# A change to a kernel

A Trainium2 kernel in raw Bass. Each change is traced through the code before it is run; then its result is given, and at the end why.

## The inputs

From the reference program:

~~~python
kernel_name = 'mk_gnn_resnorm_d1_gnn_r64_1c26e5'
_drawn_inputs = setup_inputs
def setup_inputs(seed: int=0):
    np.random.seed(seed)
    _w = jnp.asarray
    def _rec_inputs():
        import jax
        import jax.numpy as jnp
        _gk = jax.random.key(seed)
        x = -0.0005121 + 1.001 * jax.random.normal(jax.random.fold_in(_gk, 1), (50000, 64), jnp.float32)
        src = jax.random.randint(jax.random.fold_in(_gk, 2), (25000,), 0, 50000, jnp.int32)
        dst = jax.random.randint(jax.random.fold_in(_gk, 3), (25000,), 0, 50000, jnp.int32)
        _o = jnp.argsort(dst, stable=True)
        src = src[_o]
        dst = dst[_o]
        edge_attr_64 = -9.77346e-05 + 0.999888 * jax.random.normal(jax.random.fold_in(_gk, 12), (25000, 64), jnp.float32)
        return (x, src, dst, edge_attr_64)
    x, src, dst, edge_attr_64 = _rec_inputs()
    def _L0_gnn_setup():
        import jax, jax.numpy as jnp
        import numpy as np
        N_NODES = 50000
        key = jax.random.key(seed)
        ks = jax.random.split(key, 8)
        d = 64
        n_edges = 12500
        h = 256
        in_dim = 3 * d
        return {'node_feat': jax.random.normal(ks[0], (N_NODES, d), dtype=jnp.float32), 'edge_feat': jax.random.normal(ks[1], (n_edges, d), dtype=jnp.float32), 'senders': jax.random.randint(ks[2], (n_edges,), 0, N_NODES, dtype=jnp.int32), 'receivers': jax.random.randint(ks[3], (n_edges,), 0, N_NODES, dtype=jnp.int32), 'W1': jax.random.normal(ks[4], (in_dim, h), dtype=jnp.float32) * (1.0 / np.sqrt(in_dim)), 'b1': jnp.zeros((h,), dtype=jnp.float32), 'W2': jax.random.normal(ks[5], (h, d), dtype=jnp.float32) * (1.0 / np.sqrt(h)), 'b2': jnp.zeros((d,), dtype=jnp.float32)}
    _L0_gnn_all = _L0_gnn_setup()
    _L0_gnn_in = {k: v for k, v in _L0_gnn_all.items() if k in ('W1', 'b1', 'W2', 'b2')}
    del _L0_gnn_all
    return {'x': x, 'src': src, 'dst': dst, 'edge_attr_64': edge_attr_64, 'L0_gnn_W1': _L0_gnn_in['W1'], 'L0_gnn_b1': _L0_gnn_in['b1'], 'L0_gnn_W2': _L0_gnn_in['W2'], 'L0_gnn_b2': _L0_gnn_in['b2']}
def setup_inputs(seed=0):
    import zlib
    import numpy as np
    out = dict(_drawn_inputs(seed))
    spreads = {'L0_gnn_b1': (0.0, 0.1), 'L0_gnn_b2': (0.0, 0.1)}
    factors = {}
    for name, (base, spread) in spreads.items():
        noise = np.random.default_rng([zlib.crc32(name.encode()), seed]).standard_normal(out[name].shape)
        drawn = base * np.exp(spread * noise) if base else spread * noise
        out[name] = jnp.asarray(drawn.astype(out[name].dtype))
    for name, factor in factors.items():
        out[name] = (out[name] * factor).astype(out[name].dtype)
    return out
~~~

## The kernel

This version passes the check below. Parts that the changes do not touch are left out, as marked.

~~~python
import concourse.bass as bass
from concourse import mybir
from contextlib import ExitStack
ALU = mybir.AluOpType
ACT = mybir.ActivationFunctionType
F32 = mybir.dt.float32
F16 = mybir.dt.float16
I32 = mybir.dt.int32
AX_X = mybir.AxisListType.X
P = 128
D = 64
H = 256
N_NODES = 50000
N_EDGES = 25000
MACRO = 4 * P
MACROS = 98
N_PAD = MACROS * MACRO
BINS = N_PAD // P
ET = -(-N_EDGES // P)
E_PAD = ET * P
ROW = D + 2
TRASH = N_PAD
EPS = 1e-5
STEP = 14
PAIRS = STEP // 2
STEPS = ET // STEP
BC = BINS // 4
LOAD_PARTS = 4
PART = ET // LOAD_PARTS
ZERO_PARTS = 8
FULL = 1 << 17
def gnn_kernel(nc, x, x_cols, src, dst, dst_next, edge, w1, b1, w2, b2, out):
    in_rows = nc.dram_tensor("in_rows", [N_PAD + P, ROW], F32)
    out_rows = nc.dram_tensor("out_rows", [N_PAD + P, ROW], F32)
    tables = [out_rows, in_rows]
    with ExitStack() as ctx:
        def sb(name, shape, dt=F32):
            return ctx.enter_context(nc.sbuf_tensor(name, shape, dt))
        def psum(name, shape, dt=F32):
            return ctx.enter_context(nc.psum_tensor(name, shape, dt))
        def sem(name):
            return ctx.enter_context(nc.semaphore(name))
# ... lines 43 to 51 left out
        packed = sb("packed", [P, ET, ROW])
        ends_i = sb("ends_i", [P, 3, ET], I32)
        bins_i = sb("bins_i", [P, 3, ET], I32)
        ends = sb("ends", [P, 3, ET])
# ... lines 56 to 59 left out
        before = sb("before", [P, P], F16)
# ... lines 61 to 64 left out
        rank = sb("rank", [P, STEP])
        over = sb("over", [P, STEP])
# ... lines 67 to 70 left out
        tile_first = sb("tile_first", [P, BINS])
# ... lines 72 to 74 left out
        next_below = sb("next_below", [P, BINS])
        row_hot = sb("row_hot", [P, BINS])
# ... lines 77 to 79 left out
        worst = sb("worst", [P, 3])
        worst_wide = sb("worst_wide", [P, P])
        first_edge = sb("first_edge", [1, BINS + 1])
        sizes = sb("sizes", [1, BINS])
        verdict = sb("verdict", [1, 3])
        unfit = sb("unfit", [1, 1], I32)
        window_start = sb("window_start", [1, BINS], I32)
        init = sb("init", [P, BINS // 4, ROW])
        edge_part = [init[:].rearrange("p c d -> p (c d)")[:, n * PART * D:(n + 1) * PART * D] for n in range(2)]
        zeros = sb("zeros", [P, BINS // ZERO_PARTS, ROW])
        trash_row = sb("trash_row", [P, 1])
        idx_wide = [sb(f"idx_wide{j}", [P, P]) for j in range(2)]
        same = [sb(f"same{j}", [P, P]) for j in range(2)]
        junk = sb("junk", [P, P])
        dup = [sb(f"dup{j}", [P, 4]) for j in range(2)]
        row_index = [sb(f"row_index{j}", [P, 1], I32) for j in range(2)]
        stage = [sb(f"stage{j}", [P, ROW]) for j in range(2)]
        x_t = [sb(f"x_t{b}", [P, 4, D]) for b in range(2)]
        rows_t = [[sb(f"rows_t{j}{b}", [P, 4, ROW]) for b in range(2)] for j in range(2)]
# ... lines 99 to 118 left out
        ps_agg = [psum(f"ps_agg{b}", [P, MACRO]) for b in range(2)]
        ps_hid = [psum(f"ps_hid{b}", [P, 2, MACRO]) for b in range(2)]
        ps_yT = psum("ps_yT", [P, MACRO])
        ps_y = psum("ps_y", [P, 4, P])
        ps_rank = [ps_yT, ps_y[:].rearrange("p j n -> p (j n)")]
        weights_in = sem("weights_in")
        ends_in = sem("ends_in")
        edges_in = [sem(f"edges_in{n}") for n in range(LOAD_PARTS)]
        zeros_made = sem("zeros_made")
        out_zeroed = sem("out_zeroed")
        packed_ready = sem("packed_ready")
        edges_packed = sem("edges_packed")
        in_stored = sem("in_stored")
        prep_chain = sem("prep_chain")
        triangles = sem("triangles")
        hot_made = sem("hot_made")
        ranked = sem("ranked")
        pair_counted = sem("pair_counted")
        rank_read = sem("rank_read")
        slot_chain = sem("slot_chain")
        slots_made = sem("slots_made")
        rows_hot = sem("rows_hot")
# ... lines 141 to 185 left out
        stored = [sem(f"stored{b}") for b in range(2)]
        INIT = 5 * 16
        HALF = MACROS // 2
        block = ctx.enter_context(nc.Block())
        @block.sync
        def _(sp):
            for k, e in enumerate((src, dst, dst_next)):
                sp.dma_start(ends_i[:, k, :], e.rearrange("(p t) -> p t", p=P)).then_inc(ends_in, 16)
            edge_parts = edge.rearrange("(p t) d -> p (t d)", p=P)
            for n in range(LOAD_PARTS):
                if n >= 2:
                    sp.wait_ge(edges_packed, n - 1)
                sp.dma_start(edge_part[n % 2], edge_parts[:, n * PART * D:(n + 1) * PART * D]).then_inc(edges_in[n], 16)
            sp.dma_start(w_agg[:], w1[0:P, :]).then_inc(weights_in, 16)
            for half in range(2):
                sp.dma_start(w_x[half * D:(half + 1) * D, :], w1[P:P + D, :]).then_inc(weights_in, 16)
            sp.dma_start(w_2[:], w2.rearrange("(c p) d -> p c d", p=P)).then_inc(weights_in, 16)
            with nc.allow_non_contiguous_dma(reason="256 values"):
                sp.dma_start(b_1[:], b1.rearrange("(c p) -> p c", p=P)).then_inc(weights_in, 16)
            sp.dma_start(b_2[:], b2.rearrange("(o d) -> o d", o=1).to_broadcast([P, D])).then_inc(weights_in, 16)
            sp.wait_ge(packed_ready, 2)
            sp.wait_ge(edges_packed, LOAD_PARTS)
            sp.wait_ge(out_zeroed, ZERO_PARTS * 16)
            sp.dma_start(in_rows[0:E_PAD, :].rearrange("(p t) d -> p (t d)", p=P), packed[:].rearrange("p t d -> p (t d)")).then_inc(in_stored, 16)
            sp.wait_ge(in_stored, 16)
            sp.wait_ge(unfit_ready, 1)
            with sp.If(sp.value_load(unfit[0:1, 0:1], min_val=0, max_val=1) > 0):
                sp.wait_ge(tables_ready, 1)
                sp.sem_inc(in_rows_new, 1)
            def load_in_rows(k, b):
                m = k * 2 + b
                starts = nc.values_load_multi_w_load_instructions(window_start[0:1, bass.ds(m * 4, 4)], engines=(mybir.EngineType.SP,), min_val=0, max_val=N_PAD - P)[1]
                for j in range(4):
                    sp.dma_start(rows_t[1][b][:, j, :], in_rows[bass.ds(starts[j], P), :]).then_inc(rows_in[b], 16)
            def load_out_rows(k, b):
                m = k * 2 + b
                sp.dma_start(rows_t[0][b][:], out_rows[bass.ds(m * MACRO, MACRO), :].rearrange("(j p) d -> p j d", p=P)).then_inc(rows_in[b], 16)
            def load_rows(k, b):
                m = k * 2 + b
                sp.wait_ge(agg_ready, m - 1)
                sp.wait_ge(hot_ready, m * 2 - 2)
                load_out_rows(k, b)
                load_in_rows(k, b)
            def load_x(k, b, first=False):
                m = k * 2 + b
                if not first:
                    sp.wait_ge(hid_ready, m - 1)
                    sp.wait_ge(xb_ready, m - 1)
                sp.dma_start(x_T[b][:], x_cols[:, bass.ds(m * (MACRO // 2), MACRO // 2)]).then_inc(x_in[b], 16)
                sp.dma_start(x_t[b][:], x[bass.ds(m * MACRO, MACRO), :].rearrange("(j p) d -> p j d", p=P)).then_inc(x_in[b], 16)
            load_in_rows(0, 0)
            load_in_rows(0, 1)
            load_x(0, 0, True)
            load_x(0, 1, True)
            sp.wait_ge(tables_ready, 1)
            load_out_rows(0, 0)
            load_out_rows(0, 1)
# ... lines 243 to 252 left out
        def _(pool):
# ... lines 254 to 257 left out
            nc.gpsimd.memset(ones[:], 1.0).then_inc(triangles, 1)
            nc.gpsimd.iota(tile_first[:], [[P, BINS]], base=0, channel_multiplier=0, allow_small_or_imprecise_dtypes=True).then_inc(triangles, 1)
            nc.gpsimd.iota(tile_first_col[:], [[BC * P, 4]], base=0, channel_multiplier=P, allow_small_or_imprecise_dtypes=True).then_inc(triangles, 1)
            nc.gpsimd.memset(row_length[:], float(ET)).then_inc(triangles, 1)
            nc.gpsimd.memset(one_col[:], 1.0).then_inc(triangles, 1)
            nc.gpsimd.iota(bin_iota[:], [[1, BINS]], base=0, channel_multiplier=0, allow_small_or_imprecise_dtypes=True).then_inc(triangles, 1)
            pool.wait_ge(init_made, 4)
            nc.gpsimd.affine_select(out=before[:], in_=before[:], compare_op=ALU.is_gt, fill=0.0, base=0, pattern=[[1, P]], channel_multiplier=-1).then_inc(triangles, 1)
            nc.gpsimd.affine_select(out=not_before[:], in_=not_before[:], compare_op=ALU.is_ge, fill=0.0, base=0, pattern=[[-1, P]], channel_multiplier=1).then_inc(triangles, 1)
            nc.gpsimd.affine_select(out=ident[:], in_=ident[:], compare_op=ALU.not_equal, fill=1.0, base=0, pattern=[[-1, P]], channel_multiplier=1).then_inc(consts, 1)
            nc.gpsimd.affine_select(out=earlier[:], in_=earlier[:], compare_op=ALU.is_gt, fill=0.0, base=0, pattern=[[-1, P]], channel_multiplier=1).then_inc(consts, 1)
            nc.gpsimd.memset(eps[:], EPS).then_inc(consts, 1)
            nc.gpsimd.memset(stage[0][:], 0.0).then_inc(consts, 1)
# ... lines 271 to 274 left out
            nc.gpsimd.iota(trash_row[:], [[0, 1]], base=TRASH, channel_multiplier=1, allow_small_or_imprecise_dtypes=True).then_inc(consts, 1)
            def scatter(u, i):
                t = u * STEP + i
                pool.wait_ge(staged, t + 1)
                pool.wait_ge(slot_made, t + 1)
                pool.sem_inc(scatters_begun, 1)
                nc.gpsimd.indirect_dma_start(
                    out=out_rows[:, :], out_offset=bass.IndirectOffsetOnAxis(ap=slot[i][:], axis=0),
                    in_=staged_rows[i][:], in_offset=None, bounds_check=N_PAD - 1, oob_is_err=False).then_inc(scattered[i], 16)
            pool.wait_ge(out_zeroed, ZERO_PARTS * 16)
            with pool.Fori(0, STEPS) as u:
                for i in range(STEP):
                    scatter(u, i)
            for i in range(STEP):
                pool.wait_ge(scattered[i], 16 * STEPS)
            pool.wait_ge(in_stored, 16)
            def add_all():
                nc.gpsimd.memset(init[:], 0.0).then_inc(init_made, 1)
                pool.wait_ge(init_made, 5)
                nc.gpsimd.iota(init[:, :, D:D + 1], [[0, BINS // 4]], base=0, channel_multiplier=1, allow_small_or_imprecise_dtypes=True).then_inc(init_made, 1)
                nc.gpsimd.iota(window_start[:], [[P, BINS]], base=0, channel_multiplier=0).then_inc(init_made, 1)
                for q in range(4):
                    lo = q * (BINS // 4) * P
                    if q:
                        for j in range(2):
                            pool.wait_ge(table_settled[j], 16 * q)
                    nc.gpsimd.iota(init[:, :, D + 1:D + 2], [[P, BINS // 4]], base=lo, channel_multiplier=1, allow_small_or_imprecise_dtypes=True).then_inc(init_made, 1)
                    pool.wait_ge(init_made, 8 + q)
                    for j in range(2):
                        pool.dma_start(tables[j][lo:lo + (BINS // 4) * P, :].rearrange("(c p) d -> p c d", p=P), init[:]).then_inc(table_settled[j], 16)
                for j in range(2):
                    pool.dma_start(tables[j][TRASH:TRASH + P, :], init[:, 0, :]).then_inc(table_settled[j], 16)
                with pool.Fori(0, ET) as t:
                    for j in range(2):
                        pool.wait_ge(stage_ready[j], t + 1)
                        pool.wait_ge(dup_chain[j], t * 4 + 4)
                        pool.wait_ge(table_settled[j], t * 16 + INIT)
                        pool.sem_inc(additions_begun, 1)
                        nc.gpsimd.indirect_dma_start(
                            out=tables[j][:, :], out_offset=bass.IndirectOffsetOnAxis(ap=row_index[j][:], axis=0),
                            in_=stage[j][:], in_offset=None, compute_op=ALU.add).then_inc(table_settled[j], 16)
                for j in range(2):
                    pool.wait_ge(table_settled[j], INIT + 16 * ET)
            pool.wait_ge(unfit_ready, 1)
            with pool.If(pool.value_load(unfit[0:1, 0:1], min_val=0, max_val=1) > 0):
                add_all()
            pool.sem_inc(tables_ready, 1)
            pool.wait_ge(weights_in, 6 * 16)
            def step(k, b, first=False):
                m = k * 2 + b
                pool.wait_ge(x_in[b], k * 32 + 32)
                if not first:
                    pool.wait_ge(res_ready, m - 1)
                nc.gpsimd.tensor_tensor(xb[b][:], x_t[b][:], b_2[:].unsqueeze(1).to_broadcast([P, 4, D]), ALU.add).then_inc(xb_ready, 1)
            def store(k, b):
                m = k * 2 + b
                pool.wait_ge(y_done, m + 1)
                pool.dma_start(out[bass.ds(m * MACRO, MACRO), :].rearrange("(j p) d -> p j d", p=P), y_t[b][:]).then_inc(stored[b], 16)
            step(0, 0, True)
            step(0, 1, True)
# ... lines 335 to 340 left out
            for b in range(2):
                pool.wait_ge(stored[b], 16 * HALF)
        @block.vector
        def _(dve):
            nc.vector.memset(zeros[:], 0.0).then_inc(zeros_made, 1)
            nc.vector.memset(first_edge[0:1, BINS:BINS + 1], float(E_PAD)).then_inc(verdict_chain, 1)
            dve.wait_ge(ends_in, 3 * 16)
            nc.vector.tensor_scalar(bins_i[:, 0:2, :], ends_i[:, 0:2, :], 7, None, ALU.logical_shift_right).then_inc(prep_chain, 1)
            nc.vector.tensor_scalar(bins_i[:, 2, :], ends_i[:, 0, :], P - 1, None, ALU.bitwise_and).then_inc(prep_chain, 1)
            nc.vector.tensor_copy(ends[:], ends_i[:]).then_inc(prep_chain, 1)
            dve.wait_ge(prep_chain, 3)
            nc.vector.tensor_copy(bins[:], bins_i[:, 0:2, :]).then_inc(prep_chain, 1)
            nc.vector.tensor_copy(packed[:, :, D], bins_i[:, 2, :]).then_inc(packed_ready, 1)
            nc.vector.tensor_copy(packed[:, :, D + 1], ends[:, 1, :]).then_inc(packed_ready, 1)
            nc.vector.tensor_tensor(fall[:], ends[:, 1, :], ends[:, 2, :], ALU.subtract).then_inc(prep_chain, 1)
            dve.wait_ge(prep_chain, 5)
            nc.vector.tensor_scalar(bin_base[:], bins[:, 0, :], float(P), None, ALU.mult).then_inc(prep_chain, 1)
            nc.vector.tensor_reduce(worst[:, 0:1], fall[:], AX_X, ALU.max).then_inc(prep_chain, 1)
            dve.wait_ge(prep_chain, 7)
            dve.wait_ge(triangles, 8)
            nc.vector.tensor_scalar(next_below[:], tile_first[:], ends[:, 2, ET - 1:ET], None, ALU.is_gt).then_inc(rows_hot, 1)
            dve.wait_ge(rows_hot, 1)
            nc.vector.scalar_tensor_tensor(out=row_hot[:], in0=tile_first[:], scalar=ends[:, 1, 0:1], in1=next_below[:], op0=ALU.is_gt, op1=ALU.subtract).then_inc(rows_hot, 1)
            AHEAD = 3
            def bin_hots(u, q, first=False):
                if not first:
                    dve.wait_ge(pair_counted, (u - 1) * PAIRS + q + 1)
                for i in (2 * q, 2 * q + 1):
                    t = u * STEP + i
                    nc.vector.tensor_scalar(bin_hot[i][:], bin_iota[:], bins[:, 0, bass.ds(t, 1)], None, ALU.is_equal).then_inc(hot_made, 1)
            def read_ranks(u, q, first=False):
                for i in (2 * q, 2 * q + 1):
                    t = u * STEP + i
                    dve.wait_ge(ranked, t + 1)
                    if not (first and i < 4):
                        dve.wait_ge(rank_read, t - 3)
                    if not first:
                        dve.wait_ge(slot_chain, u * 2)
                    nc.vector.tensor_tensor_reduce(out=bin_junk[i % 4][:], in0=ps_rank[i % 2][:, 0:BINS], in1=bin_hot[i][:], scale=1.0, scalar=0.0, op0=ALU.mult, op1=ALU.add, accum_out=rank[:, i:i + 1]).then_inc(rank_read, 1)
            def place(u, first=False):
                dve.wait_ge(rank_read, u * STEP + STEP)
                if not first:
                    dve.wait_ge(slots_made, u)
                nc.vector.tensor_scalar(over[:], rank[:], float(P), float(FULL), ALU.is_ge, ALU.mult).then_inc(slot_chain, 1)
                dve.wait_ge(slot_chain, u * 2 + 1)
                nc.vector.tensor_tensor(placed[:], rank[:], over[:], ALU.add).then_inc(slot_chain, 1)
                dve.wait_ge(slot_chain, u * 2 + 2)
                nc.vector.tensor_tensor(slots[:, bass.ds(u * STEP, STEP)], placed[:], bin_base[:, bass.ds(u * STEP, STEP)], ALU.add).then_inc(slots_made, 1)
            for q in range(AHEAD):
                bin_hots(0, q, True)
            for c in range(4):
                dve.wait_ge(rows_picked, c + 1)
                nc.vector.tensor_scalar(smaller[:, c, :], ps_hid[c // 2][0:BC, c % 2, 0:ET], tile_first_col[:, c:c + 1], None, ALU.is_lt).then_inc(start_chain, 1)
            dve.wait_ge(start_chain, 4)
            nc.vector.tensor_reduce(smaller_count[:], smaller[:], AX_X, ALU.add).then_inc(start_chain, 1)
            dve.wait_ge(start_chain, 5)
            for c in range(4):
                bank = ps_hid[c // 2][0:BC, c % 2, :]
                nc.vector.scalar_tensor_tensor(out=start_col[:, c:c + 1], in0=smaller_count[:, c:c + 1], scalar=bank[:, ET:ET + 1], in1=bank[:, ET + 1:ET + 2], op0=ALU.mult, op1=ALU.add).then_inc(start_chain, 1)
            dve.wait_ge(starts_turned, 1)
            nc.vector.tensor_copy(first_edge[0:1, 0:BINS], ps_agg[0][0:1, 0:BINS]).then_inc(verdict_chain, 1)
            dve.wait_ge(verdict_chain, 2)
            nc.vector.tensor_tensor(sizes[:], first_edge[0:1, 1:BINS + 1], first_edge[0:1, 0:BINS], ALU.subtract).then_inc(verdict_chain, 1)
            nc.vector.tensor_scalar(window_start[:], first_edge[0:1, 0:BINS], float(E_PAD - P), None, ALU.min).then_inc(verdict_chain, 1)
            dve.wait_ge(verdict_chain, 4)
            nc.vector.tensor_reduce(verdict[:, 0:1], sizes[:], AX_X, ALU.max).then_inc(verdict_chain, 1)
            for q in range(PAIRS):
                read_ranks(0, q, True)
                if q + AHEAD < PAIRS:
                    bin_hots(0, q + AHEAD, True)
                else:
                    bin_hots(1, q + AHEAD - PAIRS)
            place(0, True)
            with dve.Fori(1, STEPS - 1) as u:
                for q in range(PAIRS):
                    read_ranks(u, q)
                    if q + AHEAD < PAIRS:
                        bin_hots(u, q + AHEAD)
                    else:
                        bin_hots(u + 1, q + AHEAD - PAIRS)
                place(u)
            for q in range(PAIRS):
                read_ranks(STEPS - 1, q)
                if q + AHEAD < PAIRS:
                    bin_hots(STEPS - 1, q + AHEAD)
            place(STEPS - 1)
            dve.wait_ge(slots_made, STEPS)
            nc.vector.tensor_reduce(worst[:, 1:2], slots[:], AX_X, ALU.max).then_inc(verdict_chain, 1)
            dve.wait_ge(verdict_chain, 6)
            nc.vector.scalar_tensor_tensor(out=worst[:, 2:3], in0=worst[:, 1:2], scalar=float(1 - FULL), in1=worst[:, 0:1], op0=ALU.add, op1=ALU.max).then_inc(verdict_chain, 1)
            dve.wait_ge(verdict_chain, 7)
            nc.vector.tensor_copy(worst_wide[:], worst[:, 2:3].to_broadcast([P, P])).then_inc(worst_ready, 1)
            dve.wait_ge(worst_turned, 1)
            nc.vector.tensor_reduce(verdict[:, 1:2], ps_hid[0][0:1, 0, 0:P], AX_X, ALU.max).then_inc(verdict_chain, 1)
            dve.wait_ge(verdict_chain, 8)
            nc.vector.scalar_tensor_tensor(out=verdict[:, 2:3], in0=verdict[:, 0:1], scalar=float(-P), in1=verdict[:, 1:2], op0=ALU.add, op1=ALU.max).then_inc(verdict_chain, 1)
            dve.wait_ge(verdict_chain, 9)
            nc.vector.tensor_scalar(unfit[:], verdict[:, 2:3], 0.0, None, ALU.is_gt).then_inc(unfit_ready, 1)
            def add_all():
                dve.wait_ge(consts, 9)
                with dve.Fori(0, ET) as t:
                    for j in range(2):
                        nc.vector.tensor_copy(idx_wide[j][:], ends[:, j, bass.ds(t, 1)].to_broadcast([P, P])).then_inc(idx_wide_ready[j], 1)
                    for j in range(2):
                        dve.wait_ge(idx_row_ready[j], t + 1)
                        nc.vector.tensor_scalar(same[j][:], ps_hid[j][:, 0, 0:P], idx_wide[j][:, 0:1], None, ALU.is_equal).then_inc(same_ready[j], 1)
                        dve.wait_ge(same_ready[j], t + 1)
                        nc.vector.tensor_tensor_reduce(out=junk[:], in0=same[j][:], in1=earlier[:], scale=1.0, scalar=0.0, op0=ALU.mult, op1=ALU.add, accum_out=dup[j][:, 0:1]).then_inc(dup_chain[j], 1)
                        nc.vector.tensor_tensor(dup[j][:, 1:2], trash_row[:], idx_wide[j][:, 0:1], ALU.subtract).then_inc(dup_chain[j], 1)
                        dve.wait_ge(dup_chain[j], t * 4 + 2)
                        nc.vector.tensor_scalar(dup[j][:, 2:3], dup[j][:, 0:1], 1.0, dup[j][:, 1:2], ALU.min, ALU.mult).then_inc(dup_chain[j], 1)
                        dve.wait_ge(dup_chain[j], t * 4 + 3)
                        dve.wait_ge(table_settled[j], t * 16 + INIT)
                        nc.vector.tensor_tensor(row_index[j][:], dup[j][:, 2:3], idx_wide[j][:, 0:1], ALU.add).then_inc(dup_chain[j], 1)
                        dve.wait_ge(dup_chain[j], t * 4 + 4)
# ... lines 456 to 459 left out
            def hots(k, b, first=False):
                m = k * 2 + b
                dve.wait_ge(rows_in[b], k * 80 + 80)
                if not first:
                    dve.wait_ge(agg_ready, m - 1)
                nc.vector.tensor_tensor(in_local[b][:], rows_t[1][b][:, :, D + 1], base[b][:], ALU.subtract).then_inc(local_ready, 1)
                nc.vector.tensor_tensor(hot[0][b][:], iota_row[:].unsqueeze(1).to_broadcast([P, 4, P]), rows_t[0][b][:, :, D].unsqueeze(2).to_broadcast([P, 4, P]), ALU.is_equal).then_inc(hot_ready, 1)
                dve.wait_ge(local_ready, m * 2 + 1)
                nc.vector.tensor_tensor(hot[1][b][:], iota_row[:].unsqueeze(1).to_broadcast([P, 4, P]), in_local[b][:].unsqueeze(2).to_broadcast([P, 4, P]), ALU.is_equal).then_inc(hot_ready, 1)
                nc.vector.tensor_scalar(base[b][:], base[b][:], float(2 * MACRO), None, ALU.add).then_inc(local_ready, 1)
            def agg_copy(k, b):
                m = k * 2 + b
                dve.wait_ge(agg_ready, m + 1)
                nc.vector.tensor_copy(agg_T[b][:], ps_agg[b][:]).then_inc(agg_copied, 1)
# ... lines 474 to 494 left out
            def scales(k, b, first=False):
                m = k * 2 + b
                dve.wait_ge(std_ready, m + 1)
                if not first:
                    dve.wait_ge(y_done, m - 1)
                nc.vector.reciprocal(rstd[b][:], std[b][:]).then_inc(rstd_ready, 1)
                dve.wait_ge(rstd_ready, m + 1)
                nc.vector.scalar_tensor_tensor(out=shift[b][:], in0=mean[b][:], scalar=-1.0, in1=rstd[b][:], op0=ALU.mult, op1=ALU.mult).then_inc(shift_ready, 1)
# ... lines 503 to 525 left out
            norm(HALF - 2, 1)
            scales(HALF - 2, 1)
            norm(HALF - 1, 0)
            scales(HALF - 1, 0)
            norm(HALF - 1, 1)
            scales(HALF - 1, 1)
        @block.scalar
        def _(act):
            act.wait_ge(zeros_made, 1)
            part = BINS // ZERO_PARTS * P
            for q in range(ZERO_PARTS):
                act.dma_start(out_rows[q * part:(q + 1) * part, :].rearrange("(p c) d -> p (c d)", p=P), zeros[:].rearrange("p c d -> p (c d)")).then_inc(out_zeroed, 16)
            nc.scalar.preload_act_table(ACT.Sqrt)
            act.wait_ge(packed_ready, 2)
            def stage_rows(u, i, first=False):
                t = u * STEP + i
                if not first:
                    act.wait_ge(scattered[i], u * 16)
                nc.scalar.copy(staged_rows[i][:], packed[:, bass.ds(t, 1), :].rearrange("p o d -> p (o d)")).then_inc(staged, 1)
                act.wait_ge(slots_made, u + 1)
                nc.scalar.copy(slot[i][:], slots[:, bass.ds(t, 1)]).then_inc(slot_made, 1)
            for n in range(LOAD_PARTS):
                act.wait_ge(edges_in[n], 16)
                nc.scalar.copy(packed[:, n * PART:(n + 1) * PART, 0:D], edge_part[n % 2].rearrange("p (t d) -> p t d", d=D)).then_inc(edges_packed, 1)
            act.wait_ge(edges_packed, LOAD_PARTS)
            for i in range(STEP):
                stage_rows(0, i, True)
            with act.Fori(1, STEPS) as u:
                for i in range(STEP):
                    stage_rows(u, i)
            def add_all():
                with act.Fori(0, ET) as t:
                    for j in range(2):
                        act.wait_ge(sums_ready[j], t + 1)
                        act.wait_ge(table_settled[j], t * 16 + INIT)
                        nc.scalar.copy(stage[j][:, 0:D], ps_hid[j][:, 1, 0:D]).then_inc(stage_ready[j], 1)
            act.wait_ge(unfit_ready, 1)
            with act.If(act.value_load(unfit[0:1, 0:1], min_val=0, max_val=1) > 0):
                add_all()
            act.wait_ge(consts, 9)
            act.wait_ge(weights_in, 6 * 16)
            def relu(k, b):
                m = k * 2 + b
                act.wait_ge(hid_ready, m + 1)
                for c in range(2):
                    last = nc.scalar.activation(hid[b][:, c, :], ps_hid[b][:, c, :], ACT.Relu, bias=b_1[:, c:c + 1])
                last.then_inc(relu_done, 1)
            def stds(k, b):
                m = k * 2 + b
                act.wait_ge(mv_ready, m + 1)
                nc.scalar.activation(std[b][:], var_d[b][:], ACT.Sqrt, bias=eps[:], scale=1.0 / D).then_inc(std_ready, 1)
            def finish(k, b, first=False):
                m = k * 2 + b
                act.wait_ge(shift_ready, m + 1)
                if not first:
                    act.wait_ge(stored[b], k * 16)
                for j in range(4):
                    last = nc.scalar.activation(y_t[b][:, j, :], res[b][:, j, :], ACT.Identity, bias=shift[b][:, j:j + 1], scale=rstd[b][:, j:j + 1])
                last.then_inc(y_done, 1)
            def y_copy(k, b):
                m = k * 2 + b
                act.wait_ge(yT_ready, m + 1)
                nc.scalar.copy(y_T[b][:], ps_yT[:]).then_inc(yT_copied, 1)
            relu(0, 0)
# ... lines 590 to 612 left out
        def _(pe):
            def count(bank, lhsT, rhs, start=False):
                return nc.tensor.matmul(bank, lhsT, rhs, start=start, stop=True, skip_group_check=True)
            def rank_pair(u, q, first=False):
                even, odd = 2 * q, 2 * q + 1
                t = u * STEP + even
                pe.wait_ge(hot_made, t + 2)
                count(ps_rank[0][:, 0:BINS], before[:], bin_hot[even][:], first).then_inc(ranked, 1)
                count(ps_rank[1][:, 0:BINS], ones[:], bin_hot[even][:], first)
                count(ps_rank[1][:, 0:BINS], before[:], bin_hot[odd][:]).then_inc(ranked, 1)
                pe.wait_ge(rank_read, t + 1)
                count(ps_rank[0][:, 0:BINS], not_before[:], bin_hot[even][:])
                count(ps_rank[0][:, 0:BINS], ones[:], bin_hot[odd][:])
                pe.wait_ge(rank_read, t + 2)
                count(ps_rank[1][:, 0:BINS], not_before[:], bin_hot[odd][:]).then_inc(pair_counted, 1)
            pe.wait_ge(triangles, 8)
            pe.wait_ge(consts, 9)
            pe.wait_ge(rows_hot, 2)
            for c in range(4):
                bank = ps_hid[c // 2][0:BC, c % 2, :]
                tiles = slice(c * BC, (c + 1) * BC)
                nc.tensor.matmul(bank[:, 0:ET], row_hot[:, tiles], ends[:, 1, :], start=True, stop=True)
                nc.tensor.matmul(bank[:, ET:ET + 1], row_hot[:, tiles], one_col[:], start=True, stop=True)
                nc.tensor.matmul(bank[:, ET + 1:ET + 2], next_below[:, tiles], row_length[:], start=True, stop=True).then_inc(rows_picked, 1)
            pe.wait_ge(start_chain, 9)
            for c in range(4):
                last = nc.tensor.matmul(ps_agg[0][0:1, c * BC:(c + 1) * BC], start_col[:, c:c + 1], ident[0:BC, 0:BC], start=True, stop=True)
            last.then_inc(starts_turned, 1)
            for q in range(PAIRS):
                rank_pair(0, q, q == 0)
            with pe.Fori(1, STEPS) as u:
                for q in range(PAIRS):
                    rank_pair(u, q)
            pe.wait_ge(worst_ready, 1)
            nc.tensor.transpose(ps_hid[0][:, 0, 0:P], worst_wide[:], ident[:]).then_inc(worst_turned, 1)
            def add_all():
                pe.wait_ge(edges_packed, LOAD_PARTS)
                with pe.Fori(0, ET) as t:
                    for j in range(2):
                        pe.wait_ge(idx_wide_ready[j], t + 1)
                        nc.tensor.transpose(ps_hid[j][:, 0, 0:P], idx_wide[j][:], ident[:]).then_inc(idx_row_ready[j], 1)
                    for j in range(2):
                        pe.wait_ge(same_ready[j], t + 1)
                        nc.tensor.matmul(ps_hid[j][:, 1, 0:D], same[j][:], packed[:, bass.ds(t, 1), 0:D].rearrange("p o d -> p (o d)"), start=True, stop=True).then_inc(sums_ready[j], 1)
                    for j in range(2):
                        pe.wait_ge(stage_ready[j], t + 1)
            pe.wait_ge(unfit_ready, 1)
            with pe.If(pe.value_load(unfit[0:1, 0:1], min_val=0, max_val=1) > 0):
                add_all()
            pe.wait_ge(weights_in, 6 * 16)
            def gather(k, b, first=False):
                m = k * 2 + b
                pe.wait_ge(hot_ready, m * 2 + 2)
                if not first:
                    pe.wait_ge(agg_copied, m - 1)
                for j in range(4):
                    for side in range(2):
                        half = slice(D, P) if side == 0 else slice(0, D)
                        mm = nc.tensor.matmul(ps_agg[b][half, j * P:(j + 1) * P], rows_t[side][b][:, j, 0:D], hot[side][b][:, j, :], start=True, stop=True)
                mm.then_inc(agg_ready, 1)
            def agg_part(b, c):
                nc.tensor.matmul(ps_hid[b][:, c, :], w_agg[:, c * P:(c + 1) * P], agg_T[b][:], start=True, stop=False)
            def x_part(b, c, half, stop):
                rows = slice(half * D, (half + 1) * D)
                tiles = ps_hid[b][:, c, half * (MACRO // 2):(half + 1) * (MACRO // 2)]
                return nc.tensor.matmul(tiles, w_x[rows, c * P:(c + 1) * P], x_T[b][rows], start=False, stop=stop)
            def layer1_start(k, b):
                m = k * 2 + b
                pe.wait_ge(agg_copied, m + 1)
                pe.wait_ge(x_in[b], k * 32 + 32)
                agg_part(b, 0)
                agg_part(b, 1)
                x_part(b, 0, 0, False)
                x_part(b, 1, 1, False).then_inc(hid_crossed, 1)
            def layer1_end(k, b):
                m = k * 2 + b
                pe.wait_ge(hid_crossed, m + 1)
                x_part(b, 1, 0, True)
                x_part(b, 0, 1, True).then_inc(hid_ready, 1)
            def layer2(k, b, first=False):
                m = k * 2 + b
                pe.wait_ge(relu_done, m + 1)
                if not first:
                    pe.wait_ge(yT_copied, m)
                for c in range(2):
                    mm = nc.tensor.matmul(ps_yT[c * D:(c + 1) * D, :], w_2[:, c, :], hid[b][:, c, :], start=True, stop=True)
                mm.then_inc(yT_ready, 1)
            def turn_y(k, b, first=False):
                m = k * 2 + b
                pe.wait_ge(yT_copied, m + 1)
                if not first:
                    pe.wait_ge(res_ready, m)
                for j in range(4):
                    mm = nc.tensor.transpose(ps_y[:, j, :], y_T[b][:, j * P:(j + 1) * P], ident[:])
                mm.then_inc(y_ready, 1)
# ... lines 708 to 730 left out
def kernel(x, src, dst, edge_attr_64, L0_gnn_W1, L0_gnn_b1, L0_gnn_W2, L0_gnn_b2):
# ... lines 732 to 734 left out
    def padded(a, rows, value):
        a = np.asarray(a)
        return np.concatenate([a, np.full((rows - a.shape[0],) + a.shape[1:], value, a.dtype)])
# ... lines 738 to 746 left out
    args = [nc.dram_tensor(f"{n}_dram", a.shape, mybir.dt.from_np(a.dtype), kind="ExternalInput").ap() for n, a in arrays.items()]
    result = nc.dram_tensor("out_dram", (N_PAD, D), F32, kind="ExternalOutput").ap()
# ... lines 749 to 752 left out
~~~

## The check

Each version is built for the chip and then run in the instruction-level simulator with its race detector on. The run must end, and the outputs must be finite and agree with the reference within bounds. A version can fail by a data race, a semaphore race, a deadlock, NaN or inf, wrong values, a read of memory that it has not written, or a refusal by the build. The simulator fills memory that was never written with NaN and refuses most reads of bytes that still belong to an earlier tile.

## Change 1, to the kernel above

~~~diff
--- before.py
+++ after.py
@@ -25,9 +25,14 @@
 PAIRS = STEP // 2
 STEPS = ET // STEP
 BC = BINS // 4
-LOAD_PARTS = 4
-PART = ET // LOAD_PARTS
-ZERO_PARTS = 8
+PART_STEPS = 3
+PARTS = [(s * STEP, min(s + PART_STEPS, STEPS) * STEP) for s in range(0, STEPS, PART_STEPS)]
+LOAD_PARTS = len(PARTS)
+PART = PART_STEPS * STEP
+BAND = 32
+BANDS = P // BAND
+BAND_DMAS = 4
+ROOM = [(0, 2, 1), (2, 6, 2), (6, STEPS, BANDS)]
 FULL = 1 << 17
 def gnn_kernel(nc, x, x_cols, src, dst, dst_next, edge, w1, b1, w2, b2, out):
     in_rows = nc.dram_tensor("in_rows", [N_PAD + P, ROW], F32)
@@ -86,7 +91,8 @@
         window_start = sb("window_start", [1, BINS], I32)
         init = sb("init", [P, BINS // 4, ROW])
         edge_part = [init[:].rearrange("p c d -> p (c d)")[:, n * PART * D:(n + 1) * PART * D] for n in range(2)]
-        zeros = sb("zeros", [P, BINS // ZERO_PARTS, ROW])
+        packed_rows = packed[:].rearrange("p t d -> p (t d)")
+        zeros = sb("zeros", [BC, BAND * ROW])
         trash_row = sb("trash_row", [P, 1])
         idx_wide = [sb(f"idx_wide{j}", [P, P]) for j in range(2)]
         same = [sb(f"same{j}", [P, P]) for j in range(2)]
@@ -192,10 +198,14 @@
             for k, e in enumerate((src, dst, dst_next)):
                 sp.dma_start(ends_i[:, k, :], e.rearrange("(p t) -> p t", p=P)).then_inc(ends_in, 16)
             edge_parts = edge.rearrange("(p t) d -> p (t d)", p=P)
-            for n in range(LOAD_PARTS):
+            def load_edges(n):
+                lo, hi = PARTS[n]
                 if n >= 2:
                     sp.wait_ge(edges_packed, n - 1)
-                sp.dma_start(edge_part[n % 2], edge_parts[:, n * PART * D:(n + 1) * PART * D]).then_inc(edges_in[n], 16)
+                sp.dma_start(edge_part[n % 2][:, 0:(hi - lo) * D], edge_parts[:, lo * D:hi * D]).then_inc(edges_in[n], 16)
+            load_edges(0)
+            sp.wait_ge(out_zeroed, BANDS * BAND_DMAS * 16)
+            load_edges(1)
             sp.dma_start(w_agg[:], w1[0:P, :]).then_inc(weights_in, 16)
             for half in range(2):
                 sp.dma_start(w_x[half * D:(half + 1) * D, :], w1[P:P + D, :]).then_inc(weights_in, 16)
@@ -204,10 +214,13 @@
                 sp.dma_start(b_1[:], b1.rearrange("(c p) -> p c", p=P)).then_inc(weights_in, 16)
             sp.dma_start(b_2[:], b2.rearrange("(o d) -> o d", o=1).to_broadcast([P, D])).then_inc(weights_in, 16)
             sp.wait_ge(packed_ready, 2)
-            sp.wait_ge(edges_packed, LOAD_PARTS)
-            sp.wait_ge(out_zeroed, ZERO_PARTS * 16)
-            sp.dma_start(in_rows[0:E_PAD, :].rearrange("(p t) d -> p (t d)", p=P), packed[:].rearrange("p t d -> p (t d)")).then_inc(in_stored, 16)
-            sp.wait_ge(in_stored, 16)
+            in_parts = in_rows[0:E_PAD, :].rearrange("(p t) d -> p (t d)", p=P)
+            for n, (lo, hi) in enumerate(PARTS):
+                sp.wait_ge(edges_packed, n + 1)
+                sp.dma_start(in_parts[:, lo * ROW:hi * ROW], packed_rows[:, lo * ROW:hi * ROW]).then_inc(in_stored, 16)
+                if n + 2 < LOAD_PARTS:
+                    load_edges(n + 2)
+            sp.wait_ge(in_stored, LOAD_PARTS * 16)
             sp.wait_ge(unfit_ready, 1)
             with sp.If(sp.value_load(unfit[0:1, 0:1], min_val=0, max_val=1) > 0):
                 sp.wait_ge(tables_ready, 1)
@@ -281,13 +294,14 @@
                 nc.gpsimd.indirect_dma_start(
                     out=out_rows[:, :], out_offset=bass.IndirectOffsetOnAxis(ap=slot[i][:], axis=0),
                     in_=staged_rows[i][:], in_offset=None, bounds_check=N_PAD - 1, oob_is_err=False).then_inc(scattered[i], 16)
-            pool.wait_ge(out_zeroed, ZERO_PARTS * 16)
-            with pool.Fori(0, STEPS) as u:
-                for i in range(STEP):
-                    scatter(u, i)
+            for first, end, bands in ROOM:
+                pool.wait_ge(out_zeroed, bands * BAND_DMAS * 16)
+                with pool.Fori(first, end) as u:
+                    for i in range(STEP):
+                        scatter(u, i)
             for i in range(STEP):
                 pool.wait_ge(scattered[i], 16 * STEPS)
-            pool.wait_ge(in_stored, 16)
+            pool.wait_ge(in_stored, LOAD_PARTS * 16)
             def add_all():
                 nc.gpsimd.memset(init[:], 0.0).then_inc(init_made, 1)
                 pool.wait_ge(init_made, 5)
@@ -358,9 +372,6 @@
             nc.vector.tensor_reduce(worst[:, 0:1], fall[:], AX_X, ALU.max).then_inc(prep_chain, 1)
             dve.wait_ge(prep_chain, 7)
             dve.wait_ge(triangles, 8)
-            nc.vector.tensor_scalar(next_below[:], tile_first[:], ends[:, 2, ET - 1:ET], None, ALU.is_gt).then_inc(rows_hot, 1)
-            dve.wait_ge(rows_hot, 1)
-            nc.vector.scalar_tensor_tensor(out=row_hot[:], in0=tile_first[:], scalar=ends[:, 1, 0:1], in1=next_below[:], op0=ALU.is_gt, op1=ALU.subtract).then_inc(rows_hot, 1)
             AHEAD = 3
             def bin_hots(u, q, first=False):
                 if not first:
@@ -377,17 +388,41 @@
                     if not first:
                         dve.wait_ge(slot_chain, u * 2)
                     nc.vector.tensor_tensor_reduce(out=bin_junk[i % 4][:], in0=ps_rank[i % 2][:, 0:BINS], in1=bin_hot[i][:], scale=1.0, scalar=0.0, op0=ALU.mult, op1=ALU.add, accum_out=rank[:, i:i + 1]).then_inc(rank_read, 1)
-            def place(u, first=False):
+            def place(u, bands, first=False):
                 dve.wait_ge(rank_read, u * STEP + STEP)
                 if not first:
                     dve.wait_ge(slots_made, u)
-                nc.vector.tensor_scalar(over[:], rank[:], float(P), float(FULL), ALU.is_ge, ALU.mult).then_inc(slot_chain, 1)
+                nc.vector.tensor_scalar(over[:], rank[:], float(bands * BAND), float(FULL), ALU.is_ge, ALU.mult).then_inc(slot_chain, 1)
                 dve.wait_ge(slot_chain, u * 2 + 1)
                 nc.vector.tensor_tensor(placed[:], rank[:], over[:], ALU.add).then_inc(slot_chain, 1)
                 dve.wait_ge(slot_chain, u * 2 + 2)
                 nc.vector.tensor_tensor(slots[:, bass.ds(u * STEP, STEP)], placed[:], bin_base[:, bass.ds(u * STEP, STEP)], ALU.add).then_inc(slots_made, 1)
             for q in range(AHEAD):
                 bin_hots(0, q, True)
+            for q in range(PAIRS):
+                read_ranks(0, q, True)
+                if q + AHEAD < PAIRS:
+                    bin_hots(0, q + AHEAD, True)
+                else:
+                    bin_hots(1, q + AHEAD - PAIRS)
+            place(0, ROOM[0][2], True)
+            for first, end, bands in ROOM:
+                with dve.Fori(max(first, 1), min(end, STEPS - 1)) as u:
+                    for q in range(PAIRS):
+                        read_ranks(u, q)
+                        if q + AHEAD < PAIRS:
+                            bin_hots(u, q + AHEAD)
+                        else:
+                            bin_hots(u + 1, q + AHEAD - PAIRS)
+                    place(u, bands)
+            for q in range(PAIRS):
+                read_ranks(STEPS - 1, q)
+                if q + AHEAD < PAIRS:
+                    bin_hots(STEPS - 1, q + AHEAD)
+            place(STEPS - 1, BANDS)
+            nc.vector.tensor_scalar(next_below[:], tile_first[:], ends[:, 2, ET - 1:ET], None, ALU.is_gt).then_inc(rows_hot, 1)
+            dve.wait_ge(rows_hot, 1)
+            nc.vector.scalar_tensor_tensor(out=row_hot[:], in0=tile_first[:], scalar=ends[:, 1, 0:1], in1=next_below[:], op0=ALU.is_gt, op1=ALU.subtract).then_inc(rows_hot, 1)
             for c in range(4):
                 dve.wait_ge(rows_picked, c + 1)
                 nc.vector.tensor_scalar(smaller[:, c, :], ps_hid[c // 2][0:BC, c % 2, 0:ET], tile_first_col[:, c:c + 1], None, ALU.is_lt).then_inc(start_chain, 1)
@@ -404,26 +439,6 @@
             nc.vector.tensor_scalar(window_start[:], first_edge[0:1, 0:BINS], float(E_PAD - P), None, ALU.min).then_inc(verdict_chain, 1)
             dve.wait_ge(verdict_chain, 4)
             nc.vector.tensor_reduce(verdict[:, 0:1], sizes[:], AX_X, ALU.max).then_inc(verdict_chain, 1)
-            for q in range(PAIRS):
-                read_ranks(0, q, True)
-                if q + AHEAD < PAIRS:
-                    bin_hots(0, q + AHEAD, True)
-                else:
-                    bin_hots(1, q + AHEAD - PAIRS)
-            place(0, True)
-            with dve.Fori(1, STEPS - 1) as u:
-                for q in range(PAIRS):
-                    read_ranks(u, q)
-                    if q + AHEAD < PAIRS:
-                        bin_hots(u, q + AHEAD)
-                    else:
-                        bin_hots(u + 1, q + AHEAD - PAIRS)
-                place(u)
-            for q in range(PAIRS):
-                read_ranks(STEPS - 1, q)
-                if q + AHEAD < PAIRS:
-                    bin_hots(STEPS - 1, q + AHEAD)
-            place(STEPS - 1)
             dve.wait_ge(slots_made, STEPS)
             nc.vector.tensor_reduce(worst[:, 1:2], slots[:], AX_X, ALU.max).then_inc(verdict_chain, 1)
             dve.wait_ge(verdict_chain, 6)
@@ -532,9 +547,10 @@
         @block.scalar
         def _(act):
             act.wait_ge(zeros_made, 1)
-            part = BINS // ZERO_PARTS * P
-            for q in range(ZERO_PARTS):
-                act.dma_start(out_rows[q * part:(q + 1) * part, :].rearrange("(p c) d -> p (c d)", p=P), zeros[:].rearrange("p c d -> p (c d)")).then_inc(out_zeroed, 16)
+            tiles = out_rows[0:N_PAD, :].rearrange("(t s) d -> t (s d)", s=P)
+            for band in range(BANDS):
+                for q in range(BAND_DMAS):
+                    act.dma_start(tiles[q * BC:(q + 1) * BC, band * BAND * ROW:(band + 1) * BAND * ROW], zeros[:]).then_inc(out_zeroed, 16)
             nc.scalar.preload_act_table(ACT.Sqrt)
             act.wait_ge(packed_ready, 2)
             def stage_rows(u, i, first=False):
@@ -544,15 +560,16 @@
                 nc.scalar.copy(staged_rows[i][:], packed[:, bass.ds(t, 1), :].rearrange("p o d -> p (o d)")).then_inc(staged, 1)
                 act.wait_ge(slots_made, u + 1)
                 nc.scalar.copy(slot[i][:], slots[:, bass.ds(t, 1)]).then_inc(slot_made, 1)
-            for n in range(LOAD_PARTS):
+            for n, (lo, hi) in enumerate(PARTS):
                 act.wait_ge(edges_in[n], 16)
-                nc.scalar.copy(packed[:, n * PART:(n + 1) * PART, 0:D], edge_part[n % 2].rearrange("p (t d) -> p t d", d=D)).then_inc(edges_packed, 1)
-            act.wait_ge(edges_packed, LOAD_PARTS)
-            for i in range(STEP):
-                stage_rows(0, i, True)
-            with act.Fori(1, STEPS) as u:
-                for i in range(STEP):
-                    stage_rows(u, i)
+                nc.scalar.copy(packed[:, lo:hi, 0:D], edge_part[n % 2][:, 0:(hi - lo) * D].rearrange("p (t d) -> p t d", d=D)).then_inc(edges_packed, 1)
+                act.wait_ge(edges_packed, n + 1)
+                if n == 0:
+                    for i in range(STEP):
+                        stage_rows(0, i, True)
+                with act.Fori(max(lo // STEP, 1), hi // STEP) as u:
+                    for i in range(STEP):
+                        stage_rows(u, i)
             def add_all():
                 with act.Fori(0, ET) as t:
                     for j in range(2):
@@ -627,6 +644,11 @@
                 count(ps_rank[1][:, 0:BINS], not_before[:], bin_hot[odd][:]).then_inc(pair_counted, 1)
             pe.wait_ge(triangles, 8)
             pe.wait_ge(consts, 9)
+            for q in range(PAIRS):
+                rank_pair(0, q, q == 0)
+            with pe.Fori(1, STEPS) as u:
+                for q in range(PAIRS):
+                    rank_pair(u, q)
             pe.wait_ge(rows_hot, 2)
             for c in range(4):
                 bank = ps_hid[c // 2][0:BC, c % 2, :]
@@ -638,11 +660,6 @@
             for c in range(4):
                 last = nc.tensor.matmul(ps_agg[0][0:1, c * BC:(c + 1) * BC], start_col[:, c:c + 1], ident[0:BC, 0:BC], start=True, stop=True)
             last.then_inc(starts_turned, 1)
-            for q in range(PAIRS):
-                rank_pair(0, q, q == 0)
-            with pe.Fori(1, STEPS) as u:
-                for q in range(PAIRS):
-                    rank_pair(u, q)
             pe.wait_ge(worst_ready, 1)
             nc.tensor.transpose(ps_hid[0][:, 0, 0:P], worst_wide[:], ident[:]).then_inc(worst_turned, 1)
             def add_all():
~~~

### Trace

1. Hunks in the diff's order.
 - Constants: `PARTS` has five parts; `BAND`=32, `BANDS`=4, `BAND_DMAS`=4, `ROOM`.
 - SBUF: `zeros` becomes [98, 2112]; `packed_rows` is a view of `packed`.
 - SP: `load_edges`, a wait on `out_zeroed` before part 1, and the `in_rows` store cut into five DMAs on `in_stored`.
 - Pool: three scatter loops, each behind its own `out_zeroed` threshold; the `in_stored` wait rises to 80.
 - DVE: `place` takes `bands`; ranking moves before the `next_below`/`row_hot`/window work.
 - ACT: sixteen zeroing DMAs by band; packing and staging interleave.
 - PE: rank pairs move before the `rows_hot` matmuls.

2. Numbers. ET=196, STEPS=14, BINS=392, BC=98, ROW=66. `PARTS` = (0,42), (42,84), (84,126), (126,168), (168,196). `init` gives 98*66=6468 floats per partition; two `edge_part` views need 2*42*64=5376. They fit. `zeros` shrinks from 49*66=3234 floats to 2112.

3. SP part loads. Can part 2 overwrite `edge_part[0]` while ACT reads it? `load_edges(2)` runs at n=0 after `sp.wait_ge(edges_packed, 1)`, the increment of the copy of part 0. At n=2 part 4 follows `edges_packed` >= 3. The last part is 28*64 floats on both sides. Each load has its own `edges_in[n]`, so `act.wait_ge(edges_in[n], 16)` identifies one DMA. The WAR hazard is closed.

4. The stores to `in_rows`. Part n reads `packed_rows[:, lo*66:hi*66]`; columns 0 to 63 come under `edges_packed` >= n+1, columns 64 and 65 under `sp.wait_ge(packed_ready, 2)`. All five share `in_stored`, but both waits ask for `LOAD_PARTS * 16` = 80, the whole total, which no subset reaches. Sound.

5. Zeroing geometry. `tiles` is [392, 8448]. Each DMA writes 98 bins by 32*66=2112 floats at `band*BAND*ROW`. Four q values cover 392 bins, four bands cover 128 rows per bin. Source and destination shapes match, and `zeros` is filled before `act.wait_ge(zeros_made, 1)` passes. All of `out_rows[0:N_PAD]` is covered once.

6. Can a scatter reach a row beyond the bands it waits for? `place(u, bands)` adds FULL where rank >= bands*32. DVE uses 1 for u=0 and loop (1,2), 2 for (2,6), 4 for (6,13) and the closing `place(STEPS - 1, BANDS)`. Pool's `ROOM` uses the same splits. So at u=1 every in-bounds slot lies in rows 0 to 31 of its bin. Average load per bin after 2 steps is 3584/392, about 9; after 6 steps about 27 against 64; at the end about 64 against 128. Overflow is unlikely, and one would set `unfit` through `worst[:, 1:2]` and take `add_all`. Values hold if the zeroes have landed first.

7. Have they? ACT issues all sixteen DMAs without a wait between them, each `.then_inc(out_zeroed, 16)`. Total 256. Pool's first wait is `pool.wait_ge(out_zeroed, 1 * 4 * 16)` = 64, then 128, then 256. Which increments make the 64? The Trainium skill's DMA page says completion is not FIFO per issuing engine, that each participating SDMA engine posts its own +1, and that two DMAs in flight sharing one semaphore let a threshold pass before the earlier one has landed. With 98 on both sides' outer dimension, k is 14 here, so each DMA also gives 2 at once from the sequencer. Sixteen DMAs give 32 before any data lands, and the other 32 may come from any mixture of the sixteen, bands 1 to 3 included.

8. Follow it: `out_zeroed` at 64 could hold a full band 0, or part of it plus increments from band 1. Pool then issues `scatter(0, 0)`, writing row bin*128+rank with rank < 32. Those are bytes of band 0. Does any other wait order them? `staged` and `slot_made` come from ACT copies, which follow `edges_in[0]`, `packed_ready` and `slots_made`; none depends on a zero DMA completing. SP's `sp.wait_ge(out_zeroed, BANDS * BAND_DMAS * 16)` guards only `load_edges(1)` and what follows on SP, so it reaches steps 3 and later indirectly through `edges_in[1]`, not steps 0 to 2. The removed Pool wait asked for the whole total; the new one does not.

9. So the wait at 64 can be met by different increments, and on an unlucky schedule a late zero would overwrite a scattered row. The wait at 128 has the same shape, and step 2 begins with only that. The wait at 256 is unambiguous.

10. Deadlock check. ACT now stops in `stage_rows(0, 0)` on `slots_made` >= 1 before packing part 1. DVE reaches `place(0)` from `rank_read`, fed by PE, which waits `triangles`, `consts` and `hot_made`; none of these depends on later edges. ACT's loops are (1,3), (3,6), (6,9), (9,12), (12,14); at u=1 `scattered[i]` >= 16 comes from Pool's u=0 trip. SP's store n waits on ACT's `edges_packed` and DVE's `packed_ready`. No cycle appears.

11. PE and DVE reorder. PE ranks first, then waits `rows_hot` 2, which DVE raises after `place(STEPS - 1, BANDS)`. `pair_counted` supplies every `bin_hots`, and the last step prefetches nothing further. Rank banks are `ps_yT` and `ps_y`; the window work uses `ps_hid` and `ps_agg[0]`, so no bank is shared. `verdict_chain` and `start_chain` keep their counts: for `verdict_chain` 2, 4, then 6 after the move.

12. `placed` and `rank` reuse: `read_ranks(u)` waits `slot_chain` >= 2u, and `place(u)` waits `slots_made` >= u. At u=13 these are 26 and 13, both reached. Parts of `lines 141 to 185` are unprinted and are not relied on.

13. Weighing. The structure, shapes and ranking arithmetic hold. The fault is the partial-threshold wait on `out_zeroed`, shared by sixteen concurrent DMAs. The ambiguity is present on every schedule; the overlap of scatter and zeroing, a data race from the same root, is its consequence. The forecast is that the detector reports a wait that different increments can meet.

Verdict before the run: it fails with a semaphore race (chance of passing: 12 in 100).

### Result

The version failed with a semaphore race.

~~~text
SemaphoreRace: Pool (I-576) waits for semaphore $108 out_zeroed >= 64, which can be met by Activation (I-2227) (incremented it to 16), Activation (I-2228) (incremented it to 32), Activation (I-2229) (incremented it to 48), Activation (I-2230) (incremented it to 64) and also by Activation (I-2239) (incremented it to 208), Activation (I-2240) (incremented it to 224), Activation (I-2241) (incremented it to 240), Activation (I-2242) (incremented it to 256): on hardware the wait may pass after either.
~~~

## Trying a fix

Steps 7 and 9 found this fault: Pool's wait for `out_zeroed` >= 64 can be met by the first four listed Activation DMAs or by others, such as the last four that bring 256. Each band needs its own semaphore, waited on to its full `BAND_DMAS * 16`; that also mends 128.

~~~diff
--- before.py
+++ after.py
@@ -132,5 +132,5 @@
         edges_in = [sem(f"edges_in{n}") for n in range(LOAD_PARTS)]
         zeros_made = sem("zeros_made")
-        out_zeroed = sem("out_zeroed")
+        out_zeroed = [sem(f"out_zeroed{band}") for band in range(BANDS)]
         packed_ready = sem("packed_ready")
         edges_packed = sem("edges_packed")
@@ -205,5 +205,6 @@
                 sp.dma_start(edge_part[n % 2][:, 0:(hi - lo) * D], edge_parts[:, lo * D:hi * D]).then_inc(edges_in[n], 16)
             load_edges(0)
-            sp.wait_ge(out_zeroed, BANDS * BAND_DMAS * 16)
+            for band in range(BANDS):
+                sp.wait_ge(out_zeroed[band], BAND_DMAS * 16)
             load_edges(1)
             sp.dma_start(w_agg[:], w1[0:P, :]).then_inc(weights_in, 16)
@@ -296,5 +297,6 @@
                     in_=staged_rows[i][:], in_offset=None, bounds_check=N_PAD - 1, oob_is_err=False).then_inc(scattered[i], 16)
             for first, end, bands in ROOM:
-                pool.wait_ge(out_zeroed, bands * BAND_DMAS * 16)
+                for band in range(bands):
+                    pool.wait_ge(out_zeroed[band], BAND_DMAS * 16)
                 with pool.Fori(first, end) as u:
                     for i in range(STEP):
@@ -551,5 +553,5 @@
             for band in range(BANDS):
                 for q in range(BAND_DMAS):
-                    act.dma_start(tiles[q * BC:(q + 1) * BC, band * BAND * ROW:(band + 1) * BAND * ROW], zeros[:]).then_inc(out_zeroed, 16)
+                    act.dma_start(tiles[q * BC:(q + 1) * BC, band * BAND * ROW:(band + 1) * BAND * ROW], zeros[:]).then_inc(out_zeroed[band], 16)
             nc.scalar.preload_act_table(ACT.Sqrt)
             act.wait_ge(packed_ready, 2)
~~~

Each band's semaphore receives exactly four increments of 16, and every wait asks for all 64, so no other DMA can meet it. Scatters in bounds stay inside bands already zeroed: ranks are cut at 32, 64 and 128. The patch needs three more semaphores, and assumes that no left-out line names `out_zeroed`. A detector that charges a scatter with all of `out_rows` could still report the later bands; a fault hidden in the reordering is the other risk. Both look small. Chance of passing: 84 in 100.

The patched version passed the check.

The pass bears out the cause: with one semaphore per band, the wait on each band's total of 64 is no longer ambiguous. The patch cures the fault, and zeroing of later bands may still overlap early scatters. SP still waits for all sixteen DMAs, as in the change, so nothing is given up but three more semaphores. The patched version was not run on a chip.

## Why change 1 failed

The rule is on the Trainium skill's DMA page: completion is not FIFO per issuing engine, and DMAs in flight that share a semaphore can fill an earlier threshold. The kernel before the change waited for `ZERO_PARTS * 16`, the total of its eight DMAs, which only all of them can give.

On a chip, Pool could scatter rows into band 0 while its zero writes are in flight, and a late zero would erase them; harm is possible, not run.

The trace in hindsight. The forecast was right; step 7 decided it. Step 8 followed it to an unordered scatter and zero write.

Step 7's count holds: 98 divides by 14, so each DMA gives 2 at once and sixteen give 32.

Step 8 is also right where it says SP's wait "reaches steps 3 and later indirectly through `edges_in[1]`, not steps 0 to 2". ACT packs and stages part by part: `stage_rows` for steps 0 to 2 needs part 0 only. The 128 wait opens steps 2 to 5, and of these only step 2 is exposed, as steps 8 and 9 together say.

One detail is false, without effect on the verdict: step 11 says that `pair_counted` supplies every `bin_hots`, but the seven calls for step 0 pass `first` as True and skip that wait.

The result settles the doubt over the 64 wait; the 128 wait is not named by the message. The pass of the patched version bears out steps 10 and 11 on the reordering: no deadlock or second fault showed behind the first.

To carry over. When a change turns one wait for a semaphore's whole total into waits for parts of it, check whether several DMAs in flight share that semaphore; if they do, a partial count does not identify which of them has landed.
